# A change to a kernel

A Trainium2 kernel in raw Bass. Each change is traced through the code before it is run; then its result is given, and at the end why.

## The inputs

The reference program's inputs, by name, type and shape:

~~~text
x: float32 [2, 2048, 512]
cond_1024: float32 [2, 512]
L0_cond_W1: float32 [512, 512]
L0_cond_b1: float32 [512]
L0_cond_W2: float32 [512, 512]
L0_cond_b2: float32 [512]
L1_cond_W_z: float32 [512, 512]
L1_cond_U_z: float32 [512, 512]
L1_cond_C_z: float32 [512, 512]
L1_cond_b_z: float32 [512]
L1_cond_W_r: float32 [512, 512]
L1_cond_U_r: float32 [512, 512]
L1_cond_C_r: float32 [512, 512]
L1_cond_b_r: float32 [512]
L1_cond_W: float32 [512, 512]
L1_cond_U: float32 [512, 512]
L1_cond_C: float32 [512, 512]
L1_cond_b: float32 [512]
~~~

## The kernel

This version passes the check below.

~~~python
from contextlib import ExitStack
import concourse.bass as bass
from concourse import mybir
ALU = mybir.AluOpType
ACT = mybir.ActivationFunctionType
F32 = mybir.dt.float32
F16 = mybir.dt.float16
I32 = mybir.dt.int32
AX_X = mybir.AxisListType.X
RMAX = bass.bass_isa.ReduceOp.max
P = 128
R, Z, H = 0, 1, 2
H_SCALE = 2.0 ** 13
EXP_MASK = 0x7F800000
def gru_kernel(nc, x, cond, W1, b1, W2, b2, W_z, U_z, C_z, b_z, W_r, U_r, C_r, b_r, W, U, C, b, out):
    B, T, D = x.shape
    K = D // P
    S = K * B
    HC = K // 2
    HS = S // 2
    TB = P // B
    NB = T // TB
    G = 3
    GM = G * K
    UN = K
    PARTS = 2
    ADDENDS = (2 * PARTS + 1, 2 * PARTS + 1, PARTS + 1)
    KEEP, NEW = 0, PARTS
    PLAIN = TB // UN - 1 - GM
    assert UN == K and PLAIN > 0
    with ExitStack() as ctx:
        def sb(name, shape, dt=F32):
            return ctx.enter_context(nc.sbuf_tensor(name, shape, dt))
        def psum(name):
            return ctx.enter_context(nc.psum_tensor(name, [P, 512], F32))
        ident = sb("ident", [P, P])
        w_in = sb("w_in", [P, GM, K, P])
        w_stage = sb("w_stage", [P, K, P])
        u_raw = sb("u_raw", [P, G, K, D])
        u_part = sb("u_part", [P, G, PARTS, K, D], F16)
        c_in = sb("c_in", [P, G, K, D])
        mlp_w = sb("mlp_w", [P, 2, K, D])
        mlp_wT = sb("mlp_wT", [P, 2, K, D])
        condT = sb("condT", [P, K, B])
        bias_in = sb("bias_in", [P, 5, K])
        mlp_pre = sb("mlp_pre", [P, 2, S])
        mlp_tanh = sb("mlp_tanh", [P, 2, S])
        mlp_sig = sb("mlp_sig", [P, 2, S])
        hidden = sb("hidden", [P, S])
        gate2 = sb("gate2", [P, S])
        v_raw = sb("v_raw", [P, G, S])
        v_bias = sb("v_bias", [P, GM, B])
        u_max = sb("u_max", [P, G])
        u_all = sb("u_all", [P, G])
        u_lim = sb("u_lim", [P, G])
        u_pow = sb("u_pow", [P, G])
        u_inv = sb("u_inv", [P, G])
        u_scale = sb("u_scale", [P, G])
        pre_scale = sb("pre_scale", [P, G])
        tanh_scale = sb("tanh_scale", [P, G])
        x_tok = sb("x_tok", [P, D])
        y_next = sb("y_next", [P, S, TB])
        y_cur = sb("y_cur", [P, S, TB])
        xp = sb("xp", [P, GM, 2 * TB, B])
        hist = sb("hist", [P, 2 * TB, S])
        oT = sb("oT", [P, S, TB])
        o_tok = sb("o_tok", [P, D])
        h_cur = sb("h_cur", [P, S])
        h_part = sb("h_part", [P, K, 2 * PARTS, B], F16)
        rh = sb("rh", [P, S])
        rh_part = sb("rh_part", [P, K, PARTS, B], F16)
        h_neg = sb("h_neg", [P, S])
        th_z = sb("th_z", [P, S])
        keep = sb("keep", [P, S])
        z_mul = sb("z_mul", [P, S])
        zn = sb("zn", [P, S])
        ps_z, ps_x, ps_o, ps_p = (psum(f"ps_{n}") for n in ("z", "x", "o", "p"))
        pair_r, pair_h = (ctx.enter_context(nc.psum_tensor(f"pair_{n}", [P, 2, 512], F32)) for n in "rh")
        ps_r, ps_h = ([pair[:, hf, :] for hf in range(2)] for pair in (pair_r, pair_h))
        SUM, TANH = 64, 96
        def cols(bank, g, m0, m1):
            a = ADDENDS[g]
            return bank[:, a * B * m0:a * B * m1].rearrange("p (m a b) -> p m a b", a=a, b=B)
        names = ("ld_misc ld_mlp ld_u ld_c ld_w ident_zero ident_ok "
                 "mlp_tr mlp_ev mlp1_mm mlp1_pre mlp1_th mlp1_sig mlp1_h mlp2_mm mlp2_pre mlp2_th mlp2_sig gate_ok "
                 "v_mm v_raw_ok v_ok umax_ok uall_ok upow scale_ok uhi u_ok w_ok "
                 "x_in x_tr y_ok y_copied proj0_mm proj0_ok wst_in proj_mm proj_ok o_sum o_tr o_ev out_st "
                 "seed0 h0_ready r0_mm r1_mm z_mm h0_mm h1_mm r0_sum r1_sum z_sum h0_sum h1_sum r0_th r1_th z_th h0_th h1_th "
                 "rh32_0 rh32_1 rh0 rh1 keep_ok zn0 zn1 h_ok hs0 hs1 copied")
        s = {n: ctx.enter_context(nc.semaphore("s_" + n)) for n in names.split()}
        block = ctx.enter_context(nc.Block())
        chunked = lambda w: w.rearrange("(c p) n -> p c n", p=P)
        kb = lambda a: a.rearrange("p (k b) -> p k b", b=B)
        UG, WG, CG = (U_r, U_z, U), (W_r, W_z, W), (C_r, C_z, C)
        half = (slice(0, HS), slice(HS, S))
        BYTES = 16 * B
        @block.sync
        def _(sp):
            for k in range(K):
                sp.dma_start(condT[:, k, :], cond[:, k * P:(k + 1) * P].rearrange("b p -> p b"),
                             allow_slow_non_contiguous=True).then_inc(s["ld_misc"], 16)
            for n, v in enumerate((b1, b2, b_r, b_z, b)):
                sp.dma_start(bias_in[:, n, :], v.rearrange("(c p) -> p c", p=P),
                             allow_slow_non_contiguous=True).then_inc(s["ld_misc"], 16)
            for n, w in enumerate(UG):
                sp.dma_start(u_raw[:, n], chunked(w)).then_inc(s["ld_u"], 16)
            for n, w in enumerate((W1, W2)):
                sp.dma_start(mlp_w[:, n], chunked(w)).then_inc(s["ld_mlp"], 16)
            for n, w in enumerate(WG):
                for m in range(K):
                    sp.dma_start(w_in[:, n * K + m], chunked(w)[:, :, m * P:(m + 1) * P]).then_inc(s["ld_w"], 16)
            for n, w in enumerate(CG):
                sp.dma_start(c_in[:, n], chunked(w)).then_inc(s["ld_c"], 16)
            xb = [x[bb].rearrange("(n t) d -> n t d", t=TB) for bb in range(B)]
            ob = [out[bb].rearrange("(n t) d -> n t d", t=TB) for bb in range(B)]
            def load_x(n):
                for bb in range(B):
                    sp.dma_start(x_tok[bb * TB:(bb + 1) * TB, :], xb[bb][n]).then_inc(s["x_in"], 16)
            def store_out(n):
                for bb in range(B):
                    sp.dma_start(ob[bb][n], o_tok[bb * TB:(bb + 1) * TB, :]).then_inc(s["out_st"], 16)
            load_x(0)
            sp.wait_ge(s["x_tr"], 1)
            load_x(1)
            sp.wait_ge(s["w_ok"], G)
            with sp.Fori(0, NB) as n:
                sp.wait_ge(s["x_tr"], sp.snap(n + 2))
                load_x(sp.snap((n + 2) % NB))
                sp.wait_ge(s["o_ev"], sp.snap(n + 1))
                store_out(sp.snap((n + (NB - 1)) % NB))
                with sp.Fori(0, GM) as i:
                    sp.wait_ge(s["proj_mm"], sp.snap(n * GM + i + 1))
                    sp.dma_start(w_stage[:, :, :], w_in[:, i]).then_inc(s["wst_in"], 16)
            sp.wait_ge(s["o_ev"], NB + 1)
            store_out(NB - 1)
            sp.wait_ge(s["x_in"], BYTES * (NB + 2))
            sp.wait_ge(s["out_st"], BYTES * (NB + 2))
        @block.gpsimd
        def _(pool):
            nc.gpsimd.memset(ident[:, :], 0.0).then_inc(s["ident_zero"], 1)
            pool.wait_ge(s["ident_zero"], 1)
            nc.gpsimd.affine_select(out=ident[:, :], in_=ident[:, :], compare_op=ALU.not_equal, fill=1.0,
                                    base=0, pattern=[[-1, P]], channel_multiplier=1).then_inc(s["ident_ok"], 1)
            pool.wait_ge(s["umax_ok"], G)
            nc.gpsimd.partition_all_reduce(u_all[:, :], u_max[:, :], P, RMAX).then_inc(s["uall_ok"], 1)
        @block.tensor
        def _(pe):
            pe.wait_ge(s["ident_ok"], 1)
            def transpose_block(bank, src):
                for c in range(K):
                    last = nc.tensor.transpose(bank[:, c * P:(c + 1) * P], src(c), ident[:, :])
                return last
            pe.wait_ge(s["ld_mlp"], 32)
            for n in range(2):
                for ki in range(K):
                    i = n * K + ki
                    if i >= 2:
                        pe.wait_ge(s["mlp_ev"], i - 1)
                    transpose_block((ps_x, ps_p)[i % 2],
                                    lambda c: mlp_w[:, n, c, ki * P:(ki + 1) * P]).then_inc(s["mlp_tr"], 1)
            pe.wait_ge(s["ld_misc"], 16 * (5 + K))
            pe.wait_ge(s["mlp_ev"], 2 * K)
            def small_product(bank, col, weight, rhs):
                for m in range(K):
                    for k in range(K):
                        last = nc.tensor.matmul(bank[:, col + m * B:col + (m + 1) * B], weight[:, k, m * P:(m + 1) * P],
                                                rhs[:, k, :], start=(k == 0), stop=(k == K - 1))
                return last
            small_product(ps_o, 0, mlp_wT[:, 0], condT).then_inc(s["mlp1_mm"], 1)
            pe.wait_ge(s["mlp1_h"], 1)
            small_product(ps_o, 0, mlp_wT[:, 1], kb(hidden[:, :])).then_inc(s["mlp2_mm"], 1)
            pe.wait_ge(s["x_in"], BYTES)
            transpose_block(ps_x, lambda c: x_tok[:, c * P:(c + 1) * P]).then_inc(s["x_tr"], 1)
            pe.wait_ge(s["ld_c"], 16 * G)
            for g in range(G):
                last = small_product(ps_p, g * S, c_in[:, g], condT)
            last.then_inc(s["v_mm"], 1)
            def projection(bank, col, weight, k):
                return nc.tensor.matmul(bank[:, col:col + P], weight[:, k, :],
                                        y_next[:, k * B:(k + 1) * B, :].rearrange("p b t -> p (b t)"),
                                        start=(k == 0), stop=(k == K - 1))
            pe.wait_ge(s["w_ok"], G)
            pe.wait_ge(s["y_ok"], 1)
            pe.wait_ge(s["v_raw_ok"], 1)
            pe.wait_ge(s["gate_ok"], 1)
            for g, bank in enumerate((ps_x, ps_o, ps_p)):
                for m in range(K):
                    for k in range(K):
                        last = projection(bank, m * P, w_in[:, g * K + m], k)
                last.then_inc(s["proj0_mm"], 1)
            pe.wait_ge(s["u_ok"], G)
            pe.wait_ge(s["seed0"], G)
            pe.wait_ge(s["h0_ready"], 1)
            def tile_product(bank, m, g, gm, k, parts, first):
                for part in range(PARTS):
                    last = nc.tensor.matmul(cols(bank, g, m, m + 1)[:, 0, 0:ADDENDS[g] - 1, :].rearrange("p a b -> p (a b)"),
                                            u_part[:, g, part, k, gm * P:(gm + 1) * P],
                                            parts[:, k, :, :].rearrange("p a b -> p (a b)"),
                                            start=first and part == 0, stop=False, skip_group_check=True)
                return last
            def steps(t0, proj=None, turn=None):
                for u in range(UN):
                    t1 = pe.snap(t0 + (u + 1))
                    for kh in range(2):
                        pe.wait_ge(s[f"hs{kh}"], t1)
                        for mh in range(2):
                            for m in range(HC):
                                for k in range(kh * HC, (kh + 1) * HC):
                                    last = tile_product(ps_r[mh], m, R, mh * HC + m, k, h_part, k == 0 and m == 0)
                            if kh == 1:
                                last.then_inc(s[f"r{mh}_mm"], 1)
                    for m in range(K):
                        for k in range(K):
                            last = tile_product(ps_z, m, Z, m, k, h_part, k == 0 and m == 0)
                    last.then_inc(s["z_mm"], 1)
                    for mh in range(2):
                        for kh in range(2):
                            if mh == 0:
                                pe.wait_ge(s[f"rh{kh}"], t1)
                            for m in range(HC):
                                for k in range(kh * HC, (kh + 1) * HC):
                                    last = tile_product(ps_h[mh], m, H, mh * HC + m, k, rh_part, k == 0 and m == 0)
                        last.then_inc(s[f"h{mh}_mm"], 1)
                    for k in ((0,), (1,), (2, 3), ())[u] if proj is not None else ():
                        if k == 0:
                            pe.wait_ge(s["wst_in"], proj[0])
                            pe.wait_ge(s["y_ok"], proj[1])
                        last = projection(ps_p, 0, w_stage, k)
                        if k == K - 1:
                            last.then_inc(s["proj_mm"], 1)
                    if turn is not None and u == 0:
                        pe.wait_ge(s["x_in"], turn[0])
                        transpose_block(ps_x, lambda c: x_tok[:, c * P:(c + 1) * P]).then_inc(s["x_tr"], 1)
                    if turn is not None and u == 1:
                        put_out(turn[1])
            def put_out(nb):
                pe.wait_ge(s["o_sum"], nb)
                transpose_block(ps_o, lambda c: oT[:, c * B:(c + 1) * B, :].rearrange("p b t -> p (b t)"))\
                    .then_inc(s["o_tr"], 1)
            with pe.Fori(0, NB) as n:
                nb = pe.snap(n + 1)
                steps(pe.snap(n * TB), turn=(pe.snap(n * BYTES + 2 * BYTES), nb))
                y_count = pe.snap(n + 2)
                with pe.Fori(0, GM) as i:
                    steps(pe.snap(n * TB + i * UN + UN), proj=(pe.snap((n * GM + i + 1) * 16), y_count))
                with pe.Fori(0, PLAIN) as i:
                    steps(pe.snap(n * TB + i * UN + (1 + GM) * UN))
            put_out(NB + 1)
        @block.scalar
        def _(act):
            A = nc.scalar.activation
            act.sem_inc(s["out_st"], BYTES)
            for n, nm in enumerate(("mlp1", "mlp2")):
                act.wait_ge(s[nm + "_pre"], 1)
                A(mlp_tanh[:, n, :], mlp_pre[:, n, :], ACT.Tanh, scale=0.5).then_inc(s[nm + "_th"], 1)
            act.wait_ge(s["scale_ok"], 1)
            for g in range(G):
                A(u_part[:, g, 0], u_raw[:, g], ACT.Copy, scale=u_scale[:, g:g + 1]).then_inc(s["uhi"], 1)
            def seed(banks, g, at):
                src = xp[:, g * K:(g + 1) * K, at, :]
                if g == Z:
                    return A(cols(banks, Z, 0, K)[:, :, ADDENDS[Z] - 1, :], src, ACT.Copy)
                a = ADDENDS[g]
                to = banks[:, :, 0:a * HS].rearrange("p h (m a b) -> p h m a b", a=a, b=B)
                return A(to[:, :, :, a - 1, :], src.rearrange("p (h m) b -> p h m b", h=2), ACT.Copy)
            act.wait_ge(s["proj0_ok"], 2 * G)
            for g, banks in ((R, pair_r), (Z, ps_z), (H, pair_h)):
                seed(banks, g, 0).then_inc(s["seed0"], 1)
            scale_reg = [act.alloc_register(f"tanh_scale_{g}") for g in range(G)]
            for g in range(G):
                act.reg_load(scale_reg[g], tanh_scale[0:1, g:g + 1].bitcast(I32))
            def tanh(to, bank, g, n, wait, t1, done):
                act.wait_ge(s[wait], t1)
                A(to, bank[:, SUM:SUM + n], ACT.Tanh, scale=scale_reg[g]).then_inc(s[done], 1)
            def steps(t0, ring, turn=None):
                for u in range(UN):
                    t1 = act.snap(t0 + (u + 1))
                    nxt = act.snap(ring + (u + 1) if u < UN - 1 else (ring + UN) % (2 * TB))
                    for hf in range(2):
                        tanh(ps_r[hf][:, TANH:TANH + HS], ps_r[hf], R, HS, f"r{hf}_sum", t1, f"r{hf}_th")
                    tanh(th_z[:, :], ps_z, Z, S, "z_sum", t1, "z_th")
                    seed(pair_r, R, nxt)
                    seed(ps_z, Z, nxt)
                    act.wait_ge(s["z_th"], t1)
                    A(z_mul[:, :], th_z[:, :], ACT.Copy, scale=H_SCALE / 2, bias=H_SCALE / 2)
                    for hf in range(2):
                        tanh(ps_h[hf][:, TANH:TANH + HS], ps_h[hf], H, HS, f"h{hf}_sum", t1, f"h{hf}_th")
                    act.wait_ge(s["h_ok"], t1)
                    seed(pair_h, H, nxt)
                    A(h_neg[:, :], h_cur[:, :], ACT.Copy, scale=-0.5)
                    A(hist[:, ring + u, :], h_cur[:, :], ACT.Copy).then_inc(s["copied"], 1)
                    if turn is not None and u == 1:
                        act.wait_ge(s["o_sum"], turn)
                        A(y_cur[:, :, :], y_next[:, :, :], ACT.Copy).then_inc(s["y_copied"], 1)
                    if turn is not None and u == 2:
                        put_out(turn)
            def put_out(nb):
                act.wait_ge(s["o_tr"], nb)
                act.wait_ge(s["out_st"], nb * BYTES if isinstance(nb, int) else act.snap(nb * BYTES))
                A(o_tok[:, :], ps_o[:, :], ACT.Copy).then_inc(s["o_ev"], 1)
            with act.Fori(0, NB) as n:
                steps(act.snap(n * TB), act.snap((n % 2) * TB), act.snap(n + 1))
                with act.Fori(0, TB // UN - 1) as i:
                    steps(act.snap(n * TB + i * UN + UN), act.snap((n % 2) * TB + i * UN + UN))
            put_out(NB + 1)
        @block.vector
        def _(dve):
            V = nc.vector
            dve.wait_ge(s["ld_u"], 16 * G)
            for g in range(G):
                V.tensor_reduce(u_max[:, g:g + 1], u_raw[:, g].rearrange("p k n -> p (k n)"), AX_X, ALU.max,
                                apply_absolute_value=True).then_inc(s["umax_ok"], 1)
            dve.wait_ge(s["uall_ok"], 1)
            V.tensor_scalar(u_lim[:, :], u_all[:, :], 1e-20, 1e20, ALU.max, ALU.min).then_inc(s["upow"], 1)
            dve.wait_ge(s["upow"], 1)
            V.tensor_scalar(u_pow[:, :].bitcast(I32), u_lim[:, :].bitcast(I32), EXP_MASK, None,
                            ALU.bitwise_and).then_inc(s["upow"], 1)
            dve.wait_ge(s["upow"], 2)
            V.tensor_scalar(u_inv[:, :].bitcast(I32), u_pow[:, :].bitcast(I32), EXP_MASK, None,
                            ALU.bitwise_xor).then_inc(s["upow"], 1)
            for g in range(G):
                V.tensor_scalar(tanh_scale[:, g:g + 1], u_pow[:, g:g + 1], 2.0 ** -28, None, ALU.mult)
            dve.wait_ge(s["upow"], 3)
            for g in range(G):
                V.tensor_scalar(pre_scale[:, g:g + 1], u_inv[:, g:g + 1], 2.0 ** (27 if g == H else 26), None, ALU.mult)
            V.tensor_scalar(u_scale[:, :], u_inv[:, :], 2.0 ** 13, None, ALU.mult).then_inc(s["scale_ok"], 1)
            dve.wait_ge(s["ld_w"], 16 * GM)
            dve.wait_ge(s["scale_ok"], 1)
            for g in range(G):
                wg = w_in[:, g * K:(g + 1) * K].rearrange("p m k n -> p (m k n)")
                V.tensor_scalar(wg, wg, pre_scale[:, g:g + 1], None, ALU.mult).then_inc(s["w_ok"], 1)
            for i in range(2 * K):
                dve.wait_ge(s["mlp_tr"], i + 1)
                V.tensor_copy(mlp_wT[:, i // K, i % K, :], (ps_x, ps_p)[i % 2][:, :]).then_inc(s["mlp_ev"], 1)
            dve.wait_ge(s["ld_misc"], 16 * (5 + K))
            def bcast(v):
                return v.unsqueeze(2).broadcast_to([P, K, B])
            for n, nm in enumerate(("mlp1", "mlp2")):
                dve.wait_ge(s[nm + "_mm"], 1)
                V.tensor_tensor(kb(mlp_pre[:, n, :]), kb(ps_o[:, 0:S]), bcast(bias_in[:, n, :]),
                                ALU.add).then_inc(s[nm + "_pre"], 1)
                dve.wait_ge(s[nm + "_th"], 1)
                V.tensor_scalar(mlp_sig[:, n, :], mlp_tanh[:, n, :], 0.5, 0.5, ALU.mult, ALU.add).then_inc(s[nm + "_sig"], 1)
                dve.wait_ge(s[nm + "_sig"], 1)
                if n == 0:
                    dve.wait_ge(s["mlp1_pre"], 1)
                    V.tensor_tensor(hidden[:, :], mlp_pre[:, 0, :], mlp_sig[:, 0, :], ALU.mult).then_inc(s["mlp1_h"], 1)
                else:
                    V.tensor_scalar(gate2[:, :], mlp_sig[:, 1, :], 2.0, None, ALU.add).then_inc(s["gate_ok"], 1)
            dve.wait_ge(s["gate_ok"], 1)
            def make_y(nb):
                dve.wait_ge(s["x_tr"], nb)
                V.tensor_tensor(y_next[:, :, :], ps_x[:, :].rearrange("p (c t) -> p c t", t=TB),
                                gate2[:, :].unsqueeze(2).broadcast_to([P, S, TB]), ALU.mult).then_inc(s["y_ok"], 1)
            make_y(1)
            dve.wait_ge(s["v_mm"], 1)
            for g in range(G):
                last = V.tensor_tensor(kb(v_raw[:, g, :]), kb(ps_p[:, g * S:(g + 1) * S]), bcast(bias_in[:, 2 + g, :]), ALU.add)
            last.then_inc(s["v_raw_ok"], 1)
            dve.wait_ge(s["v_raw_ok"], 1)
            for g in range(G):
                last = V.tensor_scalar(v_bias[:, g * K:(g + 1) * K, :], kb(v_raw[:, g, :]), pre_scale[:, g:g + 1], None, ALU.mult)
            last.then_inc(s["v_ok"], 1)
            for g in range(G):
                dve.wait_ge(s["uhi"], g + 1)
                flat = lambda a: a.rearrange("p k n -> p (k n)")
                V.scalar_tensor_tensor(flat(u_part[:, g, 1]), flat(u_raw[:, g]), u_scale[:, g:g + 1],
                                       flat(u_part[:, g, 0]), ALU.mult, ALU.subtract).then_inc(s["u_ok"], 1)
            dve.wait_ge(s["v_ok"], 1)
            for g, bank in enumerate((ps_x, ps_o, ps_p)):
                dve.wait_ge(s["proj0_mm"], g + 1)
                src = bank[:, :].rearrange("p (m b t) -> p m t b", b=B, t=TB)
                for bb in range(B):
                    V.tensor_tensor(xp[:, g * K:(g + 1) * K, 0:TB, bb], src[:, :, :, bb],
                                    v_bias[:, g * K:(g + 1) * K, bb:bb + 1].broadcast_to([P, K, TB]),
                                    ALU.add).then_inc(s["proj0_ok"], 1)
            V.memset(h_cur[:, :], 0.0)
            V.memset(h_neg[:, :], 0.0)
            V.memset(hist[:, TB:2 * TB, :], 0.0)
            V.memset(y_cur[:, :, :], 0.0)
            V.memset(h_part[:, 0:HC], 0.0).then_inc(s["hs0"], 1)
            V.memset(h_part[:, HC:K], 0.0).then_inc(s["hs1"], 1)
            V.memset(xp[:, :, TB:2 * TB, :], 0.0).then_inc(s["h0_ready"], 1)
            dve.wait_ge(s["h0_ready"], 1)
            dve.sem_inc(s["proj_mm"], 1)
            def total(bank, g, m, done):
                return V.tensor_reduce(bank[:, SUM:SUM + m * B].rearrange("p (m b) -> p m b", b=B),
                                       cols(bank, g, 0, m).rearrange("p m a b -> p m b a"), AX_X, ALU.add).then_inc(s[done], 1)
            def step(t1):
                kc = (slice(0, HC), slice(HC, K))
                def gated_high(hf):
                    dve.wait_ge(s[f"r{hf}_th"], t1)
                    V.scalar_tensor_tensor(rh_part[:, kc[hf], 0, :], kb(ps_r[hf][:, TANH:TANH + HS]), 1.0,
                                           kb(h_cur[:, half[hf]]), ALU.add, ALU.mult)
                def gated_full(hf):
                    V.scalar_tensor_tensor(rh[:, half[hf]], ps_r[hf][:, TANH:TANH + HS], 1.0, h_cur[:, half[hf]],
                                           ALU.add, ALU.mult).then_inc(s[f"rh32_{hf}"], 1)
                def gated_low(hf):
                    dve.wait_ge(s[f"rh32_{hf}"], t1)
                    V.tensor_tensor(rh_part[:, kc[hf], 1, :], kb(rh[:, half[hf]]), rh_part[:, kc[hf], 0, :],
                                    ALU.subtract).then_inc(s[f"rh{hf}"], 1)
                for hf in range(2):
                    dve.wait_ge(s[f"r{hf}_mm"], t1)
                    total(ps_r[hf], R, HC, f"r{hf}_sum")
                gated_high(0)
                gated_full(0)
                gated_high(1)
                gated_low(0)
                gated_full(1)
                gated_low(1)
                dve.wait_ge(s["z_mm"], t1)
                total(ps_z, Z, K, "z_sum")
                dve.wait_ge(s["z_th"], t1)
                V.scalar_tensor_tensor(h_part[:, :, KEEP, :], kb(th_z[:, :]), 1.0, kb(h_neg[:, :]), ALU.subtract, ALU.mult)
                V.scalar_tensor_tensor(keep[:, :], th_z[:, :], 1.0, h_neg[:, :], ALU.subtract, ALU.mult).then_inc(s["keep_ok"], 1)
                def keep_low():
                    dve.wait_ge(s["keep_ok"], t1)
                    V.tensor_tensor(h_part[:, :, KEEP + 1, :], kb(keep[:, :]), h_part[:, :, KEEP, :], ALU.subtract)
                def new_high_full(hf):
                    dve.wait_ge(s[f"h{hf}_th"], t1)
                    n = ps_h[hf][:, TANH:TANH + HS]
                    V.tensor_tensor(h_part[:, kc[hf], NEW, :], kb(z_mul[:, half[hf]]), kb(n), ALU.mult)
                    V.tensor_tensor(zn[:, half[hf]], z_mul[:, half[hf]], n, ALU.mult).then_inc(s[f"zn{hf}"], 1)
                def new_low(hf):
                    dve.wait_ge(s[f"zn{hf}"], t1)
                    V.tensor_tensor(h_part[:, kc[hf], NEW + 1, :], kb(zn[:, half[hf]]), h_part[:, kc[hf], NEW, :],
                                    ALU.subtract).then_inc(s[f"hs{hf}"], 1)
                dve.wait_ge(s["h0_mm"], t1)
                total(ps_h[0], H, HC, "h0_sum")
                keep_low()
                new_high_full(0)
                dve.wait_ge(s["h1_mm"], t1)
                total(ps_h[1], H, HC, "h1_sum")
                new_low(0)
                new_high_full(1)
                new_low(1)
                V.tensor_tensor(h_cur[:, :], keep[:, :], zn[:, :], ALU.add).then_inc(s["h_ok"], 1)
            def store_projection(count, i, ring):
                dve.wait_ge(s["proj_mm"], count)
                V.tensor_tensor(xp[:, i, bass.ds(ring, TB), :].rearrange("p t b -> p b t"),
                                ps_p[:, 0:P].rearrange("p (b t) -> p b t", t=TB),
                                v_bias[:, i, :].unsqueeze(2).broadcast_to([P, B, TB]), ALU.add).then_inc(s["proj_ok"], 1)
            def make_out(ring):
                V.scalar_tensor_tensor(oT[:, :, :], hist[:, bass.ds(ring, TB), :].rearrange("p t c -> p c t"), 1.0 / H_SCALE,
                                       y_cur[:, :, :], ALU.mult, ALU.add).then_inc(s["o_sum"], 1)
            def steps(t0, proj=None, turn=None):
                for u in range(UN):
                    step(dve.snap(t0 + (u + 1)))
                    if proj is not None and u == 2:
                        store_projection(*proj)
                    if turn is not None and u == 0:
                        make_out(turn[0])
                    if turn is not None and u == 2:
                        dve.wait_ge(s["y_copied"], turn[1])
                        make_y(turn[2])
            with dve.Fori(0, NB) as n:
                other = dve.snap(((n + 1) % 2) * TB)
                steps(dve.snap(n * TB), turn=(other, dve.snap(n + 1), dve.snap(n + 2)))
                with dve.Fori(0, GM) as i:
                    steps(dve.snap(n * TB + i * UN + UN), proj=(dve.snap(n * GM + i + 2), i, other))
                with dve.Fori(0, PLAIN) as i:
                    steps(dve.snap(n * TB + i * UN + (1 + GM) * UN))
            dve.wait_ge(s["copied"], T)
            make_out((NB - 1) % 2 * TB)
_INS = ["x", "cond_1024", "L0_cond_W1", "L0_cond_b1", "L0_cond_W2", "L0_cond_b2",
        "L1_cond_W_z", "L1_cond_U_z", "L1_cond_C_z", "L1_cond_b_z",
        "L1_cond_W_r", "L1_cond_U_r", "L1_cond_C_r", "L1_cond_b_r",
        "L1_cond_W", "L1_cond_U", "L1_cond_C", "L1_cond_b"]
def kernel(**inputs):
    import numpy as _np
    import concourse.bacc as _bacc
    from concourse import mybir as _mybir
    from concourse.bass_utils import run_bass_kernel_spmd as _run
    nc = _bacc.Bacc("TRN2", target_bir_lowering=False, num_devices=1)
    arrays, args = {}, []
    for name in _INS:
        a = _np.ascontiguousarray(inputs[name])
        arrays[f"in_{name}"] = a
        args.append(nc.dram_tensor(f"in_{name}", a.shape, _mybir.dt.from_np(a.dtype), kind="ExternalInput").ap())
    shape = inputs["x"].shape
    args.append(nc.dram_tensor("out_dram", shape, _mybir.dt.float32, kind="ExternalOutput").ap())
    gru_kernel(nc, *args)
    r = _run(nc, [arrays], core_ids=[0])
    return r.results[0]["out_dram"]
~~~

## The check

Each version is built for the chip and then run in the instruction-level simulator with its race detector on. The run must end, and the outputs must be finite and agree with the reference within bounds. A version can fail by a data race, a semaphore race, a deadlock, NaN or inf, wrong values, a read of memory that it has not written, or a refusal by the build. The simulator fills memory that was never written with NaN and refuses most reads of bytes that still belong to an earlier tile.

## Change 1, to the kernel above

~~~diff
--- before.py
+++ after.py
@@ -280,11 +280,11 @@
                         tanh(ps_r[hf][:, TANH:TANH + HS], ps_r[hf], R, HS, f"r{hf}_sum", t1, f"r{hf}_th")
                     tanh(th_z[:, :], ps_z, Z, S, "z_sum", t1, "z_th")
                     seed(pair_r, R, nxt)
-                    seed(ps_z, Z, nxt)
                     act.wait_ge(s["z_th"], t1)
                     A(z_mul[:, :], th_z[:, :], ACT.Copy, scale=H_SCALE / 2, bias=H_SCALE / 2)
-                    for hf in range(2):
-                        tanh(ps_h[hf][:, TANH:TANH + HS], ps_h[hf], H, HS, f"h{hf}_sum", t1, f"h{hf}_th")
+                    tanh(ps_h[0][:, TANH:TANH + HS], ps_h[0], H, HS, "h0_sum", t1, "h0_th")
+                    seed(ps_z, Z, nxt)
+                    tanh(ps_h[1][:, TANH:TANH + HS], ps_h[1], H, HS, "h1_sum", t1, "h1_th")
                     act.wait_ge(s["h_ok"], t1)
                     seed(pair_h, H, nxt)
                     A(h_neg[:, :], h_cur[:, :], ACT.Copy, scale=-0.5)
@@ -410,6 +410,8 @@
                 gated_low(1)
                 dve.wait_ge(s["z_mm"], t1)
                 total(ps_z, Z, K, "z_sum")
+                dve.wait_ge(s["h0_mm"], t1)
+                total(ps_h[0], H, HC, "h0_sum")
                 dve.wait_ge(s["z_th"], t1)
                 V.scalar_tensor_tensor(h_part[:, :, KEEP, :], kb(th_z[:, :]), 1.0, kb(h_neg[:, :]), ALU.subtract, ALU.mult)
                 V.scalar_tensor_tensor(keep[:, :], th_z[:, :], 1.0, h_neg[:, :], ALU.subtract, ALU.mult).then_inc(s["keep_ok"], 1)
@@ -425,13 +427,11 @@
                     dve.wait_ge(s[f"zn{hf}"], t1)
                     V.tensor_tensor(h_part[:, kc[hf], NEW + 1, :], kb(zn[:, half[hf]]), h_part[:, kc[hf], NEW, :],
                                     ALU.subtract).then_inc(s[f"hs{hf}"], 1)
-                dve.wait_ge(s["h0_mm"], t1)
-                total(ps_h[0], H, HC, "h0_sum")
-                keep_low()
                 new_high_full(0)
                 dve.wait_ge(s["h1_mm"], t1)
                 total(ps_h[1], H, HC, "h1_sum")
                 new_low(0)
+                keep_low()
                 new_high_full(1)
                 new_low(1)
                 V.tensor_tensor(h_cur[:, :], keep[:, :], zn[:, :], ALU.add).then_inc(s["h_ok"], 1)
~~~

### Trace

1. The hunks in order.
 - ACT `steps`: `seed(ps_z, Z, nxt)` moves from before the `z_th` wait to between the tanh of `ps_h[0]` and that of `ps_h[1]`. It touches bank `ps_z` and reads `xp`.
 - The loop of two `ps_h` tanh calls is unrolled, with the same semaphores `h0_sum/h0_th` and `h1_sum/h1_th`.
 - DVE `step`: `wait_ge(s["h0_mm"], t1)` and `total(ps_h[0], H, HC, "h0_sum")` move ahead of the `z_th` wait.
 - DVE: `keep_low()` moves from before `new_high_full(0)` to after `new_low(0)`. It touches `h_part[:, :, KEEP + 1, :]`, `keep` and `keep_ok`.

2. Sizes. `UN == K`, and the projection tuple has four entries, so K = 4, HC = 2, G = 3, GM = 12. With B = 2: S = 8, HS = 4, TB = 64, PLAIN = 64/4 − 1 − 12 = 3. `ps_z` addends take columns 0..39, sums 64..71, and `h_part` is [P, 4, 4, 2].

3. ACT seed: can PE start the next Z product before `ps_z` is seeded? In PE's step the Z products follow both `hs0` and `hs1` waits. `hs1` at the next count comes from `new_low(1)`, after `new_high_full(1)` waited `h1_th`. That tanh now follows the seed on ACT, which the Trainium skill calls strict FIFO. `hs1` therefore covers the seed. For `hs0` alone the seed would not be covered, but only R products run on it, and the R seed precedes the `h0` tanh. Closed.

4. Does the moved seed meet DVE in bank `ps_z`? `total(ps_z, Z, K, "z_sum")` is DVE's only access in the step, and ACT's z tanh waited `z_sum` at t1. DVE's next `ps_z` access waits the next `z_mm`, which follows PE's `hs1`. The seed's `xp` source is row `nxt`. In the first trip of the 64-step block nxt = ring + 1; in the last u it is (ring + 4) % 128, and stores to that half ended in the GM trips, at least three PLAIN trips earlier. Closed.

5. DVE's early `h0` sum: a cycle? DVE waits `h0_mm`, which PE raises after `rh0` and `rh1`. Both come from `gated_low(0)` and `gated_low(1)`, earlier in DVE's step. PE also passes Z, which needs only `hs1` and a seed from the step before. Nothing on that path needs `z_th` or `keep_ok`. ACT waits `z_sum`, issued before the new wait, then `h0_sum`, then `h1_sum`. DVE waits `z_th`, then `h0_th`; ACT's `ps_z` seed needs nothing in return. No cycle. The sum touches only bank `ps_h[0]` while PE fills `ps_h[1]`, the other 512-column half of `pair_h`, so no bank meeting either.

6. `keep_low` moved: who reads its bytes, and on what signal? It writes `h_part[:, :, KEEP + 1, :]`, that is slot 1 for every k from 0 to 3. PE's reader is `tile_product(ps_r[mh], m, R, mh * HC + m, k, h_part, ...)`, whose moving operand is `parts[:, k, :, :]`, all four slots of k. For kh = 0, k is 0 and 1, and the only new wait is `pe.wait_ge(s["hs0"], t1)`.

7. By hand. The memset raises `hs0` to 1, so PE's step with t1 = 1 runs on zeros. In DVE's `step(1)`, `new_low(0)` raises `hs0` to 2. DVE then issues `keep_low()`, which waits `keep_ok` ≥ 1 and writes slot 1 for k = 0..3. PE's step with t1 = 2 passes `hs0` ≥ 2 and reads slot 1 of k = 0 and 1. In the earlier order `keep_low()` preceded `new_low(0)` on DVE's queue, so that `hs0` increment came after the write. Now the increment comes first.

8. Does some other signal order write and read? `hs1` is raised by `new_low(1)`, after `keep_low()`, but PE waits it only at kh = 1, after the kh = 0 matmuls of both `mh`. At u = 0 of a block PE's turn waits `x_in`, a DMA count. At u = 1 `put_out` waits `o_sum`, raised by `make_out` after DVE's u = 0 step and so before the u = 1 `keep_low()`. At u = 0 of a GM trip the projection waits `wst_in` and `y_ok`, neither raised after this `keep_low()`. In a middle step (t1 = 40) nothing but `hs0` stands there, and the last pair (T − 1 to T) is alike. So DVE's write and PE's read are unordered in every step.

9. Do k = 2, 3 also race? Their reads follow `hs1`, after `keep_low()` in DVE's order. Those are covered; only the first half is exposed.

10. Weighing. The seed and the early sum hold. The fault is `keep_low()` placed behind the `hs0` increment: PE's first-half R products can read slot KEEP + 1 while DVE writes it, or still hold the old low part. The lost order exists on every schedule and first appears at the second time step. Wrong values would be small residuals of the keep term and come later. The forecast is a data race on `h_part` between VectorE and TensorE.

Verdict before the run: it fails with a data race (chance of passing: 3 in 100).

### Result

The version failed with a data race.

~~~text
RaceCondition: Single-core race (core 0)
READ(h_part) without proper synchronization with prior op WRITE(h_part) which is DVE instruction #70, but this READ is only synchronized with DVE instructions through #69.
Prior Instruction I-2196 : DVE TensorTensor wait:S[s_keep_ok]>=R[DVE_tmp_2165] out=[dt.float16@h_part_set+2:[[32, 128], [8, 4], [1, 2]]] in=[dt.float32@keep_set:[[8, 128], [1, 8]], dt.float16@h_part_set:[[32, 128], [8, 4], [1, 2]]] op=AluOpType.subtract 
Current Instruction I-468 :  PE Matmult wait:S[s_hs0]>=R[PE_tmp_465] out=[dt.float32@pair_r_set:[[1024, 128], [1, 8]]] in=[dt.float16@h_part_set:[[32, 128], [1, 8]], dt.float16@u_part_set:[[12288, 128], [1, 128]]] start_tensor_calc=True stop_tensor_calc=False tile_size=(128, 128) tile_position=(0, 0) 
~~~

## Trying a fix

Step 7 found it. Offset +2 in `h_part_set` is slot `KEEP + 1`, written by `keep_low()` (DVE #70). The PE read at k = 0, waiting on `s_hs0`, is covered only through #69. `keep_low()` must precede `new_low(0)`; directly before it keeps the move.

~~~diff
--- before.py
+++ after.py
@@ -431,6 +431,6 @@
                 dve.wait_ge(s["h1_mm"], t1)
                 total(ps_h[1], H, HC, "h1_sum")
+                keep_low()
                 new_low(0)
-                keep_low()
                 new_high_full(1)
                 new_low(1)
~~~

The `hs0` increment from `new_low(0)` again follows the slot `KEEP + 1` write on the vector queue, so the first-half R reads are covered; `hs1` comes later still. `keep_low()` waits only `keep_ok`, raised earlier in the same step, so no cycle arises, and `z_mm` still clears the old reads. No count changes. The remaining risk is a hidden fault in the moved `ps_z` seed or early `h0` sum, but both trace as ordered. Chance of passing: 94 in 100.

The patched version passed the check.

The run confirms that the restored order suffices in the simulator; the patched version was not run on a chip. It tested the moved `ps_z` seed and the early `h0` sum together, so neither is proven alone. The patch cures the fault and takes back only the move of `keep_low()` past `new_low(0)`. Splitting `keep_low()` by k half, each part ahead of its own `hs` increment, would by the code be another mend; it was not run.

## Why change 1 failed

The deciding rule is in the code and the message: a wait for an increment on a compute instruction covers the compute work that the incrementing engine issued up to it and what that engine had waited for by then, but nothing that it issues afterwards. Before the change, `keep_low()` stood ahead of `new_low(0)` on DVE's in-order queue, and that protected the slot.

A chip could be harmed too: the Trainium skill's architecture page says engines run in parallel and synchronize only through semaphores, so PE could read a stale low part (not run).

The trace in hindsight. The forecast was right, and steps 6 and 7 decided it. The message confirms B = 2 and K = 4, which step 2 had partly assumed. One overstatement: step 8 says "unordered in every step", but DVE's step T writes slot 1 with no later R product to read it; the exposed writes are those of steps 1 to T − 1. Two steps are incomplete without harm to the verdict. Step 4's `nxt = ring + 1` holds only at u = 0; before the last u it is `ring + u + 1`, in every trip. Step 6 leaves out the Z products, which also read `h_part`, but only after the `hs1` wait, so they were covered. The patched version keeps the moved `ps_z` seed and the early `h0` sum and passed, so the simulator found no fault in what steps 3 to 5 held to be safe.

To carry over. When a read or a write is moved to after an instruction that increments a semaphore on the same engine, list the accesses that follow a wait on that semaphore and conflict with it: those to the same bytes (at least one of the two writes), and in PSUM also another engine's accesses to the same bank and 32-partition quadrant, reads included. Check that each is still ordered after the moved access, by a later increment that it also waits for.
